# A change to a kernel

A Trainium2 kernel in raw Bass. Each change is traced through the code before it is run; then its result is given, and at the end why.

## The inputs

From the reference program:

~~~python
kernel_name = 'mk_recurrent_d1_jaxref_r4_1a1044'
_drawn_inputs = setup_inputs
def setup_inputs(seed: int=0):
    np.random.seed(seed)
    _w = jnp.asarray
    def _L0_attn_setup():
        import jax, jax.numpy as jnp
        import numpy as np
        BASE_THETA = 0.5
        K_DOP = 0.2
        K_NOR = 0.15
        K_SERO = 0.1
        DIM = 256
        key = jax.random.key(seed)
        ks = jax.random.split(key, 9)
        scale = 1.0 / np.sqrt(DIM)
        x = jax.random.normal(ks[0], (2, 512, DIM), dtype=jnp.float32)
        Wq = jax.random.normal(ks[1], (DIM, DIM), dtype=jnp.float32) * scale
        bq = jnp.zeros((DIM,), dtype=jnp.float32)
        Wk = jax.random.normal(ks[2], (DIM, DIM), dtype=jnp.float32) * scale
        bk = jnp.zeros((DIM,), dtype=jnp.float32)
        Wv = jax.random.normal(ks[3], (DIM, DIM), dtype=jnp.float32) * scale
        bv = jnp.zeros((DIM,), dtype=jnp.float32)
        Wo = jax.random.normal(ks[4], (DIM, DIM), dtype=jnp.float32) * scale
        bo = jnp.zeros((DIM,), dtype=jnp.float32)
        return {'x': x, 'Wq': Wq, 'bq': bq, 'Wk': Wk, 'bk': bk, 'Wv': Wv, 'bv': bv, 'Wo': Wo, 'bo': bo}
    _L0_attn_in = _L0_attn_setup()
    def _L0_ffn_setup():
        import jax, jax.numpy as jnp
        import numpy as np
        B, S, D, E, H = (4, 512, 256, 8, 1024)
        key = jax.random.key(seed)
        ks = jax.random.split(key, 7)
        scale_d = 1.0 / np.sqrt(D)
        scale_h = 1.0 / np.sqrt(H)
        return {'x': jax.random.normal(ks[0], (B, S, D), dtype=jnp.float32), 'Wr': jax.random.uniform(ks[1], (D, E), jnp.float32, -scale_d, scale_d), 'br': jnp.zeros((E,), jnp.float32), 'W1': jax.random.uniform(ks[2], (E, D, H), jnp.float32, -scale_d, scale_d), 'b1': jax.random.uniform(ks[3], (E, H), jnp.float32, -scale_d, scale_d), 'W2': jax.random.uniform(ks[4], (E, H, D), jnp.float32, -scale_h, scale_h), 'b2': jax.random.uniform(ks[5], (E, D), jnp.float32, -scale_h, scale_h)}
    _L0_ffn_in = _L0_ffn_setup()
    _d = {'L0_attn_x': _L0_attn_in['x'], 'L0_attn_Wq': _L0_attn_in['Wq'], 'L0_attn_bq': _L0_attn_in['bq'], 'L0_attn_Wk': _L0_attn_in['Wk'], 'L0_attn_bk': _L0_attn_in['bk'], 'L0_attn_Wv': _L0_attn_in['Wv'], 'L0_attn_bv': _L0_attn_in['bv'], 'L0_attn_Wo': _L0_attn_in['Wo'], 'L0_attn_bo': _L0_attn_in['bo'], 'L0_ffn_Wr': _L0_ffn_in['Wr'], 'L0_ffn_br': _L0_ffn_in['br'], 'L0_ffn_W1': _L0_ffn_in['W1'], 'L0_ffn_b1': _L0_ffn_in['b1'], 'L0_ffn_W2': _L0_ffn_in['W2'], 'L0_ffn_b2': _L0_ffn_in['b2']}
    _x0 = _d['L0_attn_x']
    _d['L0_attn_x'] = jax.random.normal(jax.random.fold_in(jax.random.key(seed), 1), (4, 1024, 256), dtype=_x0.dtype)
    del _x0
    return _d
def setup_inputs(seed=0):
    import zlib
    import numpy as np
    out = dict(_drawn_inputs(seed))
    spreads = {'L0_attn_bq': (0.0, 0.8),
     'L0_attn_bk': (0.0, 0.8),
     'L0_attn_bv': (0.0, 0.8),
     'L0_attn_bo': (0.0, 0.8),
     'L0_ffn_br': (0.0, 0.612)}
    factors = {'L0_attn_Wq': 4.104,
     'L0_attn_Wk': 3.927,
     'L0_attn_Wv': 3.808,
     'L0_attn_Wo': 3.193,
     'L0_ffn_Wr': 3.069,
     'L0_ffn_W1': 3.018,
     'L0_ffn_b1': 8.0,
     'L0_ffn_W2': 2.841,
     'L0_ffn_b2': 8.0}
    for name, (base, spread) in spreads.items():
        noise = np.random.default_rng([zlib.crc32(name.encode()), seed]).standard_normal(out[name].shape)
        drawn = base * np.exp(spread * noise) if base else spread * noise
        out[name] = jnp.asarray(drawn.astype(out[name].dtype))
    for name, factor in factors.items():
        out[name] = (out[name] * factor).astype(out[name].dtype)
    return out
~~~

## The kernel

This version passes the check below. Parts that the changes do not touch are left out, as marked.

~~~python
from contextlib import ExitStack
import concourse.bass as bass
from concourse import mybir
P = 128
F32 = mybir.dt.float32
F32R = mybir.dt.float32r
I32 = mybir.dt.int32
ALU = mybir.AluOpType
ACT = mybir.ActivationFunctionType
X = mybir.AxisListType.X
LN_EPS = 1e-5
BASE_THETA, K_SIGMOID, K_TANH, K_RELU = 0.5, 0.2, 0.15, 0.1
def block_attention_moe(nc, x, Wq, bq, Wk, bk, Wv, bv, Wo, bo, Wr, br, W1, b1, W2, b2, out):
    B, S, D = x.shape
    E, _, H = W1.shape
    DC = D // P
    HC = H // P
    TPB = S // P
    NT = B * TPB
    UNIT = 2 * P
    MAX_UNITS = NT // 2 + E - 1
    HALF = S // 2
# ... lines 23 to 25 left out
    SM = E + 2
# ... lines 27 to 29 left out
    x_rows = x.rearrange("b s d -> (b s) d")
# ... lines 31 to 35 left out
    with ExitStack() as ctx:
        def sb(name, shape, dt=F32):
            return ctx.enter_context(nc.sbuf_tensor(name, shape, dt))
        def sem(name):
            return ctx.enter_context(nc.semaphore(name))
        def view(stack, name, shape, dt=F32):
            return stack.enter_context(nc.sbuf_tensor(name, shape, dt))
        ps = ctx.enter_context(nc.psum_tensor("ps", [P, 8, 512], F32))
        ident = sb("ident", [P, P])
        before = sb("before", [P, P])
        before_r, ones_r = sb("before_r", [P, P], F32R), sb("ones_r", [P, P], F32R)
        ones = sb("ones", [P, P])
# ... lines 48 to 50 left out
        bias_cols = sb("bias_cols", [P, 3 * DC])
        BQ, BK, BV = 0, DC, 2 * DC
        bo_row = sb("bo_row", [1, D])
        br_all = sb("br_all", [P, E])
        kappa = sb("kappa", [P, 1])
        r_col = sb("r_col", [P, DC])
        attn_const = sb("attn_const", [P, D])
        M_hi, M_lo = sb("M_hi", [P, DC, D], F32R), sb("M_lo", [P, DC, D], F32R)
        G_hi, G_lo = sb("G_hi", [P, DC, D], F32R), sb("G_lo", [P, DC, D], F32R)
        R_hi, R_lo = sb("R_hi", [P, DC, SM], F32R), sb("R_lo", [P, DC, SM], F32R)
        small_w = sb("small_w", [P, DC, SM])
# ... lines 62 to 75 left out
        with ExitStack() as rows:
            xn_all = view(rows, "xn_all", [P, NT, D])
# ... lines 78 to 87 left out
        with ExitStack() as ends:
            g_tile, x_tile = view(ends, "g_tile", [P, RING, D]), view(ends, "x_tile", [P, RING, D])
        w1_raw_odd, w2_raw_odd = sb("w1_raw_odd", [P, DC, H]), sb("w2_raw_odd", [P, HC, D])
# ... lines 91 to 97 stand in the diff
            w1_raw_even = view(experts, "w1_raw_even", [P, DC, H])
            w2_raw_even = view(experts, "w2_raw_even", [P, HC, D])
            hidT_h, hidT_l = view(experts, "hidT_h", [P, HC, UNIT], F32R), view(experts, "hidT_l", [P, HC, UNIT], F32R)
        theta = sb("theta", [P, 2, S])
        tanh_s, relu_s = sb("tanh_s", [P, S]), sb("relu_s", [P, S])
# ... lines 103 to 112 left out
        std, rstd, shift = sb("std", [P, NT]), sb("rstd", [P, NT]), sb("shift", [P, NT])
# ... lines 114 to 121 left out
        column_i, column, lane = sb("column_i", [P, NT], I32), sb("column", [P, NT]), sb("lane", [P, NT])
        x0_in = [sem("x0_in0"), sem("x0_in1")]
        x_in = [None] + [sem(f"x_in{b}") for b in range(1, B)]
        small_in, wqk_in, wo_in, wv_in, router_in = (sem("small_in"), sem("wqk_in"), sem("wo_in"), sem("wv_in"),
                                                     sem("router_in"))
# ... lines 127 to 139 stand in the diff
        turned, turned_kept = sem("turned"), sem("turned_kept")
        kept_out, kept_in, xn_out = sem("kept_out"), sem("kept_in"), sem("xn_out")
        logits_done, c_ready = sem("logits_done"), sem("c_ready")
# ... lines 143 to 161 left out
        pv_done, rden_ready, half_s_ready = sem("pv_done"), sem("rden_ready"), sem("half_s_ready")
# ... lines 163 to 167 left out
        chunked = lambda w: w.rearrange("(c p) n -> p c n", p=P)
        pair_of = lambda bank: bank.rearrange("p (i d) -> p i d", d=D)
# ... lines 170 to 185 stand in the diff
        KA = K_SIGMOID / 2
        KT, KR = K_TANH / KA, K_RELU / KA
        assert KR == 1.0
        def halves(weights):
            chunks = weights.shape[1]
            return slice(0, chunks // 2), slice(chunks // 2, chunks)
# ... lines 192 to 199 left out
        def _(sp):
            def load_x(first, count, done):
                sp.dma_start(xn_all[:, first:first + count, :],
# ... lines 203 to 209 stand in the diff
                load_x(b * TPB, TPB, x_in[b])
            def load_w1(e):
                sp.dma_start(raw_of(e)[0][:, :, :], W1[e].rearrange("(c p) n -> p c n", p=P)
                             ).then_inc(w1_in[place_of(e)], 16)
            def load_w2(e):
                sp.dma_start(raw_of(e)[1][:, :, :], W2[e].rearrange("(c p) n -> p c n", p=P)
# ... lines 216 to 219 left out
            def store_xn(b):
                sp.dma_start(xn_rows[b * S:(b + 1) * S, :].rearrange("(i p) d -> p i d", p=P),
                             xn_all[:, b * TPB:(b + 1) * TPB, :]).then_inc(xn_out, 16)
            def store_turned(i):
# ... lines 224 to 234 stand in the diff
            sp.dma_start(sorted_g[NT * P:, :], x_rows[0:MAX_UNITS * UNIT - NT * P, :]).then_inc(tail_filled, 16)
            sp.wait_ge(w1_split, 2)
            load_w1(1)
            sp.wait_ge(w2_split, 2)
            load_w2(1)
            def load_b2(e):
                sp.dma_start(b2_all[e % 2][:, :], b2[e:e + 1, :].to_broadcast([P, D])).then_inc(b2_in, 16)
            def load_turned(b):
                sp.wait_ge(lnT_lo, 4 + 2 * (b - 1))
                sp.wait_ge(kept_out, 16 * 2)
                sp.dma_start(flat_xT(own_xT), kept_xT[b]).then_inc(kept_in, 16)
            def store_g(u, ready):
                sp.wait_ge(g_ready, ready)
                sp.dma_start(sorted_g[bass.ds(u * UNIT, UNIT), :].rearrange("(a p) d -> p a d", p=P), g_sb[:, :, :]
                             ).then_inc(g_stored, 16)
            sp.wait_ge(tokens_ready, 1)
            load_b2(0)
            sp.wait_ge(b2_in, 16)
            sp.wait_ge(pv_done, TPB)
# ... lines 254 to 256 left out
            sp.wait_ge(tail_filled, 16)
            sp.sem_inc(g_stored, 16)
# ... lines 259 to 293 left out
        def _(pool):
# ... lines 295 to 312 left out
            def normalize(tiles):
                for i in tiles:
                    last = nc.gpsimd.tensor_scalar(xn_all[:, i, :], xn_all[:, i, :], rstd[:, i:i + 1],
                                                   shift[:, i:i + 1], ALU.mult, ALU.add)
                last.then_inc(xn_pool, 1)
# ... lines 318 to 323 left out
            def low_w2(e):
                for i, piece in enumerate(halves(w2_hi[0])):
                    pool.wait_ge(w2_high, e * 2 + i + 1)
                    nc.gpsimd.tensor_tensor(w2_lo[e % 2][:, piece, :], raw_of(e)[1][:, piece, :],
# ... lines 328 to 337 stand in the diff
            low_w2(0)
            pool.wait_ge(masks_ready, 6)
# ... lines 340 to 368 left out
            for p, n in enumerate(COMBINED):
# ... lines 370 to 375 left out
                pool.wait_ge(half_s_ready, n + 1)
                pool.wait_ge(g_in[spot], turn * 16)
                nc.gpsimd.tensor_tensor(g_tile[:, spot, :], half, g_tile[:, spot, :], ALU.mult).then_inc(scaled, 1)
                pool.wait_ge(scaled, p + 1)
                pool.wait_ge(xt_in[spot], turn * 16)
                nc.gpsimd.tensor_tensor(g_tile[:, spot, :], g_tile[:, spot, :], x_tile[:, spot, :], ALU.add
# ... lines 382 to 390 stand in the diff
            act.dma_start(br_all[:, :], br.rearrange("(a e) -> a e", a=1).to_broadcast([P, E])).then_inc(router_in, 16)
            act.dma_start(bo_row[:, :], bo.rearrange("(a d) -> a d", a=1)).then_inc(router_in, 16)
            act.wait_ge(zeros_ready, 1)
            nc.scalar.activation(warm[:, 0:1], zeros[:, 0:1], ACT.Sqrt)
            def square_root(group, tiles):
                act.wait_ge(var_ready, group + 1)
                nc.scalar.activation(std[:, tiles], std[:, tiles], ACT.Sqrt).then_inc(std_ready, 1)
            def normalize(tiles):
                for i in tiles:
                    last = nc.scalar.activation(xn_all[:, i, :], xn_all[:, i, :], ACT.Identity,
                                                scale=rstd[:, i:i + 1], bias=shift[:, i:i + 1])
                last.then_inc(xn_act, 1)
            def batch_tiles(b):
                return slice(b * TPB, (b + 1) * TPB)
            def keep_turned(i, q):
# ... lines 406 to 410 left out
                nc.scalar.activation(kept[:, q % 2, (q // 2) * HALF:(q // 2 + 1) * HALF], ps[:, TURN_BANKS[q], :],
                                     ACT.Copy).then_inc(turned_kept, 1)
            def high_u(b, q):
                act.wait_ge(u_done, b * 4 + q + 1)
                m, h, bank = u_job(b, q)
                nc.scalar.activation(u_hi[:, m, h * HALF:(h + 1) * HALF], ps[:, bank, :], ACT.Identity,
                                     bias=r_col[:, m:m + 1]).then_inc(u_high, 1)
# ... lines 418 to 421 left out
            def high_xT(b):
                if b > 1:
                    act.wait_ge(kept_in, 16 * (b - 1))
                else:
                    act.wait_ge(turned_kept, 12)
                act.wait_ge(scores_done, b * TPB * 2)
                for k in range(DC):
                    nc.scalar.activation(xnT_hi[:, k, :], own_xT[:, k, :], ACT.Copy).then_inc(lnT_hi, 1)
            def high_w1(landed, par, raw, pieces):
                wait_apart(act, landed[0], landed[1] * 16)
                for piece in halves(raw)[pieces]:
                    nc.scalar.activation(w1_hi[par][:, piece, :], raw[:, piece, :], ACT.Copy).then_inc(w1_high, 1)
            def high_w2(landed, par, raw, pieces):
                wait_apart(act, landed[0], landed[1] * 16)
                for piece in halves(raw)[pieces]:
                    nc.scalar.activation(w2_hi[par][:, piece, :], raw[:, piece, :], ACT.Copy).then_inc(w2_high, 1)
            both = slice(0, 2)
            def acts(n, h):
                j = n % TPB
                bank, cols = ps[:, S_BANK + 2 * (j % 2) + h, :], slice(h * HALF, (h + 1) * HALF)
                act.wait_ge(scores_done, n * 2 + h + 1)
                nc.scalar.activation(theta[:, j % 2, cols], bank, ACT.Tanh, bias=c_half[:, n:n + 1], scale=0.5)
                nc.scalar.activation(tanh_s[:, cols], bank, ACT.Tanh, bias=c_all[:, n:n + 1]).then_inc(tanhs_done, 1)
# ... lines 445 to 453 left out
            def transposed_high(n):
                if n in ROUTING:
                    act.wait_ge(pT_done, n * 2 + 1)
                    nc.scalar.activation(pT_hi[n % 2][:, 0:TPB // 2, :], blocks_of(ps[:, PT_BANK, :]), ACT.Copy
                                         ).then_inc(pT_hi0, 1)
# ... lines 459 to 476 stand in the diff
                acts(0, h)
            act.wait_ge(G_done, 1)
            nc.scalar.activation(G_hi[:, :, :], pair_of(ps[:, 7, :]), ACT.Copy).then_inc(G_high, 1)
# ... lines 480 to 483 left out
            for q in range(2, 4):
                keep_turned(0, q)
# ... lines 486 to 492 stand in the diff
            exps(1)
            for q in range(2, 4):
                high_v(0, q)
            act.wait_ge(c_ready, 2)
            for n in range(1, TPB):
                if n + 1 < TPB:
                    for h in range(2):
                        if n < 3:
# ... lines 501 to 514 stand in the diff
            for q in range(4):
                high_v(1, q)
            def row_high(u):
                act.wait_ge(rowT_done, u + 1)
                nc.scalar.activation(rowT_h[:, :, :], ps[:, ROW_BANK, :].rearrange("p (c n) -> p c n", c=DC),
                                     ACT.Copy).then_inc(rowT_hi, 1)
# ... lines 521 to 537 left out
            def pick_b1(e):
                nc.scalar.activation(b1_now[:, :], b1_cols[:, bass.ds(e * HC, HC)], ACT.Copy).then_inc(b1_picked, 1)
# ... lines 540 to 606 left out
        def _(pe):
            mm = nc.tensor.matmul
            def product(dst, a_hi, a_lo, b_hi, b_lo, first, last):
# ... lines 610 to 656 stand in the diff
                    if k == DC - 1:
# ... lines 658 to 663 stand in the diff
                bank = ps[:, V_BANKS[b][q], :]
                for i in range(2):
                    cols = slice((2 * q + i) * P, (2 * q + i + 1) * P)
                    for k in range(DC):
                        last = product(bank[:, i * D:(i + 1) * D], xnT_hi[:, k, cols], xnT_lo[:, k, cols],
# ... lines 669 to 692 left out
            def values(n, routed_batch=None, inverted=()):
                for i in range(TPB):
                    if i % 4 == 0:
                        pe.wait_ge(pT_ready, n * 2 + i // 4 + 1)
                    last = product(o_bank(n)[:, 0:VW], pT_hi[n % 2][:, i, :], pT_lo[n % 2][:, i, :],
                                   v_hi[:, i, :], v_lo[:, i, :], i == 0, i == TPB - 1)
                    if i == TPB - 1:
                        last.then_inc(pv_done, 1)
                    if routed_batch is not None:
                        route(routed_batch, i)
                    for t in inverted[i] if inverted else ():
                        invert(t)
            def invert(t):
# ... lines 706 to 708 left out
                last = mm(ps[:, 7, 0:COLUMNS], at_lane[:, t, :], token_at[:, t, :], start=t == 0, stop=t == NT - 1)
                if t == NT - 1:
                    last.then_inc(tokens_placed, 1)
            def turn(i, q):
# ... lines 713 to 719 stand in the diff
                        pe.wait_ge(c_ready, i + 2)
                elif q == 1:
                    if i == 0:
                        pe.wait_ge(c_ready, 2)
                    elif i == 2:
                        pe.wait_ge(half_s_ready, 1)
# ... lines 726 to 742 left out
            def route_0(t):
                if t == 0:
                    pe.wait_ge(R_ready, 1)
                if t == 4:
                    pe.wait_ge(c_ready, 1)
                for k in range(DC):
                    cols = slice(t * P, (t + 1) * P)
                    last = product(ps[:, 6, t * SM:(t + 1) * SM], xnT_hi[:, k, cols], xnT_lo[:, k, cols],
# ... lines 751 to 763 stand in the diff
            pe.wait_ge(bv_ready, 1)
            pe.wait_ge(router_in, 16 * 3)
            for ec in range(DC):
                mm(ps[:, PT_BANK, 0:D], bv_wide[:, ec, :], woT[:, ec, :], start=ec == 0, stop=False)
            mm(ps[:, PT_BANK, 0:D], ones[0:1, :], bo_row[:, :], start=False, stop=True).then_inc(const_done, 1)
# ... lines 769 to 778 left out
            pe.wait_ge(const_kept, 1)
            transposes(0)
            pe.wait_ge(G_ready, 1)
# ... lines 782 to 785 left out
            for n in range(1, TPB - 1):
                turned_batch = n if n < 3 else None
# ... lines 788 to 794 left out
                if n == 3:
                    pe.wait_ge(masks_ready, 2)
                    pe.wait_ge(onehot_ready, 1)
                    mm(ps[:, 7, 0:E * NT], before_r[:, :], onehot[:, :, 1:], start=True, stop=False)
                    mm(ps[:, 7, 0:E * NT], ones_r[:, :], running[:, :, 0:NT], start=False, stop=True)
                    mm(ps[:, 7, E * NT:E * NT + E], ones_r[:, :], running[:, :, NT], start=True, stop=True
                       ).then_inc(ranks_done, 1)
# ... lines 802 to 821 stand in the diff
            pe.wait_ge(v_ready, 4 + 1)
            v_product(1, 2)
            pe.wait_ge(v_ready, 4 + 2)
            v_product(1, 3)
            def turn_rows(u):
                pe.wait_ge(row_in, u * 32 + 32)
                for k in range(DC):
                    for a in range(2):
                        first = (2 * k + a) * P
# ... lines 831 to 833 left out
            def hidden(u, par):
                pe.wait_ge(rowT_ready, u + 1)
                for c in range(HC):
                    cols = slice(c * P, (c + 1) * P)
                    bank = ps[:, HID_BANK + c // 2, c % 2 * UNIT:(c % 2 + 1) * UNIT]
# ... lines 839 to 886 left out
            for b in range(1, B):
# ... lines 888 to 909 left out
                if b + 1 < B:
                    pe.wait_ge(lnT_lo, 4 + DC * (b + 1))
# ... lines 912 to 920 left out
        def _(dve):
            v = nc.vector
            steps = [0]
            def step(ins):
                steps[0] += 1
                ins.then_inc(dve_step, 1)
                dve.wait_ge(dve_step, steps[0])
# ... lines 928 to 930 left out
            flat = lambda a: a[:, :, :].rearrange("p e i -> p (e i)")
            def row_statistics(tiles):
# ... lines 933 to 946 stand in the diff
                                       ).then_inc(scales_ready, 1)
            def low_xT_0(q):
                cols = slice((q // 2) * HALF, (q // 2 + 1) * HALF)
                dve.wait_ge(lnT_hi, q + 1)
                v.tensor_tensor(xnT_lo[:, q % 2, cols], ps[:, q, :], xnT_hi[:, q % 2, cols].bitcast(F32),
                                ALU.subtract).then_inc(lnT_lo, 1)
            def low_xT(b):
                for k in range(DC):
                    dve.wait_ge(lnT_hi, 4 + DC * (b - 1) + k + 1)
                    v.tensor_tensor(xnT_lo[:, k, :], own_xT[:, k, :], xnT_hi[:, k, :].bitcast(F32),
                                    ALU.subtract).then_inc(lnT_lo, 1)
            def low_u(b, q):
                dve.wait_ge(u_high, b * 4 + q + 1)
                m, h, bank = u_job(b, q)
                cols = slice(h * HALF, (h + 1) * HALF)
                v.scalar_tensor_tensor(u_lo[:, m, cols], ps[:, bank, :], r_col[:, m:m + 1],
                                       u_hi[:, m, cols].bitcast(F32), ALU.add, ALU.subtract).then_inc(u_ready, 1)
            def low_v(b, q):
                dve.wait_ge(v_high, b * 4 + q + 1)
                v.tensor_tensor(v_lo[:, 2 * q:2 * q + 2, 0:D], pair_of(ps[:, V_BANKS[b][q], :]),
                                v_hi[:, 2 * q:2 * q + 2, 0:D].bitcast(F32), ALU.subtract).then_inc(v_ready, 1)
            def score_offsets(cols, source):
                step(v.tensor_scalar(c_all[:, cols], source, kappa[:, 0:1], None, ALU.add))
                v.tensor_scalar(c_half[:, cols], c_all[:, cols], 0.5, None, ALU.mult).then_inc(c_ready, 1)
# ... lines 971 to 986 left out
            def transposed_parts(n):
                dve.wait_ge(pT_done, n * 2 + 1)
                bank = [blocks_of(ps[:, PT_BANK + h, :]) for h in range(2)]
                hi, lo = pT_hi[n % 2], pT_lo[n % 2]
                if n not in ROUTING:
                    v.tensor_copy(hi[:, 0:4, :], bank[0]).then_inc(pT_hi0, 1)
                dve.wait_ge(pT_hi0, n + 1)
                v.tensor_tensor(lo[:, 0:4, :], bank[0], hi[:, 0:4, :].bitcast(F32), ALU.subtract).then_inc(pT_ready, 1)
                dve.wait_ge(pT_hi1, n + 1)
                v.tensor_tensor(lo[:, 4:8, :], bank[1], hi[:, 4:8, :].bitcast(F32), ALU.subtract).then_inc(pT_ready, 1)
            def finish(n):
                dve.wait_ge(pv_done, n + 1)
                bank = o_bank(n)
                v.reciprocal(rden[:, n % 2:n % 2 + 1], bank[:, D:D + 1]).then_inc(rden_ready, 1)
# ... lines 1001 to 1008 left out
                v.scalar_tensor_tensor(half, bank[:, 0:D], rden[:, n % 2:n % 2 + 1], attn_const[:, :],
                                       ALU.mult, ALU.add).then_inc(half_s_ready, 1)
            v.memset(ones[:, :], 1.0)
            v.memset(v_hi[:, :, D:D + 1].bitcast(F32), 2.0)
            v.memset(v_hi[:, :, D + 1:VW].bitcast(F32), 0.0)
            v.memset(v_lo[:, :, D:VW].bitcast(F32), 0.0)
            v.memset(onehot[:, :, 0:1].bitcast(F32), 0.0)
# ... lines 1016 to 1075 stand in the diff
            row_statistics(range(2 * TPB, 3 * TPB))
            over_rows = lambda n: br_all[:, :].rearrange("p (a e) -> p a e", a=1).to_broadcast([P, n, E])
            def take_logits(tiles, source):
                count = tiles.stop - tiles.start
                step(v.tensor_tensor(by_token(logits[:, :, tiles]), source[:, :, 0:E], over_rows(count), ALU.add))
            def assign(b):
                now, after = slice(b * TPB, (b + 1) * TPB), slice(b * TPB + 1, (b + 1) * TPB + 1)
# ... lines 1083 to 1089 left out
            def take_turned(i):
                b = TURNED[i]
                dve.wait_ge(logits_done, 3 + i)
                now = slice(b * TPB, (b + 1) * TPB)
# ... lines 1094 to 1098 left out
            v.tensor_scalar(attn_const[:, :], ps[:, PT_BANK, 0:D], 0.5, None, ALU.mult).then_inc(const_kept, 1)
            dve.wait_ge(G_high, 1)
            v.tensor_tensor(G_lo[:, :, :], pair_of(ps[:, 7, :]), G_hi[:, :, :].bitcast(F32), ALU.subtract
                            ).then_inc(G_ready, 1)
            dve.wait_ge(logits_done, 2)
            take_logits(slice(0, TPB), logits_0)
# ... lines 1105 to 1114 stand in the diff
            dve.wait_ge(masks_ready, 3)
            assign(0)
            v.tensor_copy(ones_r[:, :], ones[:, :])
# ... lines 1118 to 1150 left out
            v.tensor_scalar(column[:, :], column_i[:, :], 1.0, None, ALU.mult).then_inc(slot_g_ready, 1)
            v.scalar_tensor_tensor(lane[:, :], column_i[:, :], float(-P), slot_g[:, :], ALU.mult, ALU.add
                                   ).then_inc(lanes_ready, 1)
            def lanes(pieces):
                for q in pieces:
                    some = slice(q * TPB, (q + 1) * TPB)
                    v.tensor_tensor(
                        at_lane[:, some, :],
                        lane[:, some].rearrange("p (i a) -> p i a", a=1).to_broadcast([P, TPB, P]),
                        lane_id[:, :].rearrange("p (a c) -> p a c", a=1).to_broadcast([P, TPB, P]), ALU.is_equal
                    ).then_inc(at_lane_ready, 1)
# ... lines 1162 to 1165 left out
            thetas(6)
            transposed_parts(5)
            dve.wait_ge(masks_ready, 6)
# ... lines 1169 to 1188 stand in the diff
            def row_low(u):
                dve.wait_ge(rowT_hi, u + 1)
                v.tensor_tensor(rowT_l[:, :, :], ps[:, ROW_BANK, :].rearrange("p (c n) -> p c n", c=DC),
                                rowT_h[:, :, :].bitcast(F32), ALU.subtract).then_inc(rowT_ready, 1)
            def hidden_parts(u):
                for j in range(4):
                    now = slice(2 * j, 2 * j + 2)
                    gelu = hid[:, j % 2, :].rearrange("p (c n) -> p c n", c=2)
                    dve.wait_ge(gelu_done, u * 4 + j + 1)
                    v.tensor_copy(hidT_h[:, now, :], gelu).then_inc(hidT_copied, 1)
# ... lines 1199 to 1293 left out
~~~

## The check

Each version is built for the chip and then run in the instruction-level simulator with its race detector on. The run must end, and the outputs must be finite and agree with the reference within bounds. A version can fail by a data race, a semaphore race, a deadlock, NaN or inf, wrong values, a read of memory that it has not written, or a refusal by the build. The simulator fills memory that was never written with NaN and refuses most reads of bytes that still belong to an earlier tile.

## Change 1, to the kernel above

~~~diff
--- before.py
+++ after.py
@@ -91,7 +91,7 @@
         with ExitStack() as constants:
             view(constants, "batch_0_scores", [P, 4 * S])
             wq_raw, wv_raw = view(constants, "wq_raw", [P, DC, D]), view(constants, "wv_raw", [P, DC, D])
-            wk_raw = view(constants, "wk_raw", [P, DC, D + 1])
+            wk_raw = view(constants, "wk_raw", [P, DC, D])
             wo_raw, woT = view(constants, "wo_raw", [P, DC, D]), view(constants, "woT", [P, DC, D])
             bq_wide, bv_wide = view(constants, "bq_wide", [P, DC, P]), view(constants, "bv_wide", [P, DC, P])
         with ExitStack() as experts:
@@ -127,13 +127,14 @@
         masks_ready, pool_step, dve_step = sem("masks_ready"), sem("pool_step"), sem("dve_step")
         zeros_ready, b1_rows_in, tail_filled = sem("zeros_ready"), sem("b1_rows_in"), sem("tail_filled")
         passed = sem("passed")
-        biasT_done, wk_extended, M_done, r_done, woT_done = (sem("biasT_done"), sem("wk_extended"), sem("M_done"),
-                                                             sem("r_done"), sem("woT_done"))
+        biasT_done, bias_kept, M_done, r_done, offsets_done, woT_done = (
+            sem("biasT_done"), sem("bias_kept"), sem("M_done"), sem("r_done"), sem("offsets_done"), sem("woT_done"))
         bv_ready = sem("bv_ready")
         woT_kept, wide_ready, G_done, const_done = (sem("woT_kept"), sem("wide_ready"), sem("G_done"),
                                                     sem("const_done"))
-        M_ready, r_ready, R_ready, G_high, G_ready, const_kept = (sem("M_ready"), sem("r_ready"), sem("R_ready"), sem("G_high"),
-                                                         sem("G_ready"), sem("const_kept"))
+        M_high, M_ready, r_ready, R_ready, G_high, G_ready, const_kept = (
+            sem("M_high"), sem("M_ready"), sem("r_ready"), sem("R_ready"), sem("G_high"), sem("G_ready"),
+            sem("const_kept"))
         var_ready, std_ready, scales_ready = sem("var_ready"), sem("std_ready"), sem("scales_ready")
         xn_act, xn_dve, xn_pool = sem("xn_act"), sem("xn_dve"), sem("xn_pool")
         lnT_done, lnT_hi, lnT_lo = sem("lnT_done"), sem("lnT_hi"), sem("lnT_lo")
@@ -170,16 +171,18 @@
         blocks_of = lambda bank: bank.rearrange("p (c n) -> p c n", n=P)
         S_BANK, PT_BANK, O_BANK = 0, 4, 6
         TURN_BANKS = [7, 6, 7, 6]
-        BIAS_COL, R_COL, KAPPA_COL = D, D + 3 * DC, D + 4 * DC
+        BIAS_COL, R_COL, KAPPA_COL, KEY_COL = D, D + 3 * DC, D + 4 * DC, D + 4 * DC + 1
         LW, B1_COL = E + 1, 2 * P
         HID_BANK, Y_BANK, ROW_BANK = 2, 6, 7
-        U0_BANKS, U_BANKS = [4, 5, 2, 3], [0, 1, 2, 3]
+        U_BANKS = [[4, 5, 2, 3], [1, 2, 3, 0], [0, 1, 2, 3], [0, 1, 2, 3]]
         V_BANKS = [[0, 1, 2, 3], [4, 5, 4, 5], [4, 5, 6, 7], [4, 5, 6, 7]]
         def u_job(b, q):
             if b == 0:
-                return q % 2, q // 2, U0_BANKS[q]
-            return q // 2, q % 2, U_BANKS[q]
+                return q % 2, q // 2, U_BANKS[b][q]
+            return q // 2, q % 2, U_BANKS[b][q]
         def o_bank(n):
+            if n == TPB - 2:
+                return ps[:, S_BANK, :]
             return ps[:, O_BANK + (n % 2 if n >= TPB else 0), :]
         COMBINED = list(range(6)) + [8, 6, 9, 7] + list(range(10, NT))
         place = {n: p for p, n in enumerate(COMBINED)}
@@ -203,7 +206,7 @@
                              x_rows[first * P:(first + count) * P, :].rearrange("(i p) d -> p i d", p=P)
                              ).then_inc(done, 16)
             load_x(0, 4, x0_in[0])
-            sp.dma_start(wq_raw[:, :, :], chunked(Wq)).then_inc(wqk_in, 16)
+            load_x(4, 4, x0_in[1])
             for first, src in ((BQ, bq), (BK, bk), (BV, bv)):
                 sp.dma_start(bias_rows[first:first + DC, :], src.rearrange("(c p) -> c p", p=P)).then_inc(small_in, 16)
             for b in TURNED:
@@ -224,11 +227,11 @@
                 sp.wait_ge(turned_kept, 4 * (i + 1))
                 sp.dma_start(kept_xT[TURNED[i]], flat_xT(passing_xT)).then_inc(kept_out, 16)
             sp.wait_ge(xn_act, 1)
-            sp.wait_ge(xn_dve, 1)
-            sp.wait_ge(xn_pool, 1)
+            sp.wait_ge(xn_dve, 2)
+            sp.wait_ge(xn_pool, 2)
             store_xn(0)
             for i, b in enumerate(TURNED):
-                sp.wait_ge(xn_pool, i + 2)
+                sp.wait_ge(xn_pool, i + 3)
                 store_xn(b)
                 if i < 2:
                     store_turned(i)
@@ -328,10 +331,12 @@
                                             w2_hi[e % 2][:, piece, :].bitcast(F32), ALU.subtract
                                             ).then_inc(w2_split, 1)
             pool.wait_ge(scales_ready, 1)
-            normalize(range(5, TPB))
+            normalize(range(3, 4))
             pool.wait_ge(scales_ready, 2)
+            normalize(range(6, TPB))
+            pool.wait_ge(scales_ready, 3)
             normalize(range(3 * TPB, 4 * TPB))
-            pool.wait_ge(scales_ready, 3)
+            pool.wait_ge(scales_ready, 4)
             normalize(range(2 * TPB, 3 * TPB))
             normalize(range(TPB, 2 * TPB))
             low_w1(0)
@@ -382,9 +387,8 @@
                                         ).then_inc(out_ready, 1)
         @block.scalar
         def _(act):
-            act.dma_start(xn_all[:, 4:TPB, :], x_rows[4 * P:S, :].rearrange("(i p) d -> p i d", p=P)
-                          ).then_inc(x0_in[1], 16)
-            act.dma_start(wk_raw[:, :, 0:D], chunked(Wk)).then_inc(wqk_in, 16)
+            act.dma_start(wq_raw[:, :, :], chunked(Wq)).then_inc(wqk_in, 16)
+            act.dma_start(wk_raw[:, :, :], chunked(Wk)).then_inc(wqk_in, 16)
             act.dma_start(wo_raw[:, :, :], chunked(Wo)).then_inc(wo_in, 16)
             act.dma_start(wv_raw[:, :, :], chunked(Wv)).then_inc(wv_in, 16)
             act.dma_start(small_w[:, :, 0:E], chunked(Wr)).then_inc(router_in, 16)
@@ -459,18 +463,28 @@
                 act.wait_ge(pT_done, n * 2 + 2)
                 nc.scalar.activation(pT_hi[n % 2][:, TPB // 2:, :], blocks_of(ps[:, PT_BANK + 1, :]), ACT.Copy
                                      ).then_inc(pT_hi1, 1)
-            square_root(0, batch_tiles(0))
-            act.wait_ge(scales_ready, 1)
-            normalize(range(3))
-            for q in range(4):
+            def high_M(m):
+                act.wait_ge(M_done, m + 1)
+                nc.scalar.activation(M_hi[:, m, :], ps[:, 4 + m, 0:D], ACT.Copy).then_inc(M_high, 1)
+            def high_xT_0(q):
                 act.wait_ge(lnT_done, q + 1)
                 nc.scalar.activation(xnT_hi[:, q % 2, (q // 2) * HALF:(q // 2 + 1) * HALF], ps[:, q, :],
                                      ACT.Copy).then_inc(lnT_hi, 1)
+            square_root(0, slice(0, 4))
+            act.wait_ge(scales_ready, 1)
+            normalize(range(2))
+            high_M(0)
+            square_root(1, slice(4, TPB))
+            high_M(1)
+            for q in range(3):
+                high_xT_0(q)
             act.wait_ge(r_ready, 1)
             high_u(0, 0)
-            square_root(1, batch_tiles(3))
-            for q in range(1, 4):
+            high_xT_0(3)
+            for q in range(1, 3):
                 high_u(0, q)
+            square_root(2, batch_tiles(3))
+            high_u(0, 3)
             nc.scalar.activation(warm[:, 1:2], zeros[:, 0:1], ACT.Exp)
             act.wait_ge(c_ready, 1)
             for h in range(2):
@@ -486,7 +500,7 @@
             acts(1, 1)
             transposed_high(0)
             nc.scalar.activation(warm[:, 2:3], zeros[:, 0:1], ACT.Sqrt)
-            square_root(2, slice(TPB, 3 * TPB))
+            square_root(3, slice(TPB, 3 * TPB))
             nc.scalar.activation(warm[:, 3:4], zeros[:, 0:1], ACT.Exp)
             for q in range(2):
                 high_v(0, q)
@@ -501,14 +515,18 @@
                             for q in range(2 * h, 2 * h + 2):
                                 keep_turned(n, q)
                         acts(n + 1, h)
+                        if n + 2 == TPB and h == 0:
+                            transposed_high(n)
                     if n == 1:
                         high_w1((w1_in[1], 1), 0, w1_raw_odd, both)
                     if n == 2:
                         high_w2((w2_in[1], 1), 0, w2_raw_odd, both)
-                    transposed_high(n)
+                    if n + 2 < TPB:
+                        transposed_high(n)
+                    else:
+                        high_xT(1)
                     exps(n + 1)
                 else:
-                    high_xT(1)
                     transposed_high(n)
             for q in range(4):
                 high_u(1, q)
@@ -610,47 +628,44 @@
                 mm(dst, a_hi, b_hi, start=first, stop=False)
                 mm(dst, a_hi, b_lo, start=False, stop=False)
                 return mm(dst, a_lo, b_hi, start=False, stop=last)
+            pe.wait_ge(wqk_in, 16 * 2)
+            for m in range(DC):
+                for ec in range(DC):
+                    last = mm(ps[:, 4 + m, 0:D], wq_raw[:, ec, m * P:(m + 1) * P], wk_raw[:, ec, :],
+                              start=ec == 0, stop=ec == DC - 1)
+                last.then_inc(M_done, 1)
             pe.wait_ge(masks_ready, 1)
             pe.wait_ge(small_in, 16 * 3)
             nr = 3 * DC
             nc.tensor.transpose(ps[:, 6, BIAS_COL:BIAS_COL + nr], bias_rows[:, :], ident[0:nr, 0:nr]
                                 ).then_inc(biasT_done, 1)
-            pe.wait_ge(wqk_in, 16 * 2)
-            pe.wait_ge(wk_extended, 1)
-            for m in range(DC):
-                for ec in range(DC):
-                    last = mm(ps[:, 4 + m, 0:D + 1], wq_raw[:, ec, m * P:(m + 1) * P], wk_raw[:, ec, :],
-                              start=ec == 0, stop=ec == DC - 1)
-            last.then_inc(M_done, 1)
-            for m in range(DC):
-                for ec in range(DC):
-                    mm(ps[:, 6, R_COL + m:R_COL + m + 1], wk_raw[:, ec, m * P:(m + 1) * P],
-                       bias_cols[:, BQ + ec:BQ + ec + 1], start=ec == 0, stop=ec == DC - 1)
-            pe.wait_ge(wide_ready, 1)
-            for ec in range(DC):
-                last = mm(ps[:, 6, KAPPA_COL:KAPPA_COL + 1], bq_wide[:, ec, :], bias_cols[:, BK + ec:BK + ec + 1],
-                          start=ec == 0, stop=ec == DC - 1)
-            last.then_inc(r_done, 1)
-            for q in range(4):
+            def turn_0(q):
                 k, i0 = q % 2, (q // 2) * 4
-                if q == 0:
+                if q % 2 == 0:
                     pe.wait_ge(xn_act, 1)
-                    pe.wait_ge(xn_dve, 1)
-                if q == 2:
-                    pe.wait_ge(xn_pool, 1)
+                    pe.wait_ge(xn_dve, q // 2 + 1)
+                    pe.wait_ge(xn_pool, q // 2 + 1)
                 for i in range(4):
                     last = nc.tensor.transpose(ps[:, q, i * P:(i + 1) * P],
                                                xn_all[:, i0 + i, k * P:(k + 1) * P], ident[:, :])
                 last.then_inc(lnT_done, 1)
-            pe.wait_ge(wo_in, 16)
-            for ec in range(DC):
-                for fc in range(DC):
-                    last = nc.tensor.transpose(ps[:, 7, ec * D + fc * P:ec * D + (fc + 1) * P],
-                                               wo_raw[:, fc, ec * P:(ec + 1) * P], ident[:, :])
-            last.then_inc(woT_done, 1)
+            def bias_product(column, weights, bias):
+                for m in range(DC):
+                    for ec in range(DC):
+                        last = mm(ps[:, 6, column + m:column + m + 1], weights[:, ec, m * P:(m + 1) * P],
+                                  bias_cols[:, bias + ec:bias + ec + 1], start=ec == 0, stop=ec == DC - 1)
+                return last
+            def offset_products():
+                pe.wait_ge(wide_ready, 1)
+                for ec in range(DC):
+                    mm(ps[:, 6, KAPPA_COL:KAPPA_COL + 1], bq_wide[:, ec, :], bias_cols[:, BK + ec:BK + ec + 1],
+                       start=ec == 0, stop=ec == DC - 1)
+                bias_product(KEY_COL, wq_raw, BK).then_inc(offsets_done, 1)
             def u_product(b, q, routed=(), inverted=()):
                 m, h, bank = u_job(b, q)
                 for k in range(DC):
+                    if b == 0 and q % 2 == 0:
+                        pe.wait_ge(lnT_lo, q + k + 1)
                     rows, cols = slice(m * P, (m + 1) * P), slice(h * HALF, (h + 1) * HALF)
                     last = product(ps[:, bank, :], M_hi[:, k, rows], M_lo[:, k, rows],
                                    xnT_hi[:, k, cols], xnT_lo[:, k, cols], k == 0, k == DC - 1)
@@ -658,6 +673,10 @@
                         last.then_inc(u_done, 1)
                     for t in routed[k:k + 1]:
                         route_0(t)
+                    if b == 0 and q == 0 and k == 0:
+                        offset_products()
+                    if b == 0 and q == 1:
+                        turn_0(2 + k)
                     for t in inverted[k] if inverted else ():
                         invert(t)
             def v_product(b, q, routed_batch=None):
@@ -713,7 +732,7 @@
                 b = TURNED[i]
                 k, i0 = q % 2, b * TPB + (q // 2) * 4
                 if q == 0:
-                    pe.wait_ge(xn_pool, i + 2)
+                    pe.wait_ge(xn_pool, i + 3)
                     if i == 0:
                         pe.wait_ge(G_ready, 1)
                     else:
@@ -751,13 +770,21 @@
                                    R_hi[:, k, :], R_lo[:, k, :], k == 0, k == DC - 1)
                 if t % 4 == 3:
                     last.then_inc(logits_done, 1)
-            pe.wait_ge(M_ready, 1)
-            pe.wait_ge(lnT_lo, 2)
-            u_product(0, 0, [0, 1])
-            u_product(0, 1, [2, 3])
-            pe.wait_ge(lnT_lo, 4)
-            u_product(0, 2)
-            u_product(0, 3)
+            turn_0(0)
+            turn_0(1)
+            pe.wait_ge(bias_kept, 1)
+            bias_product(R_COL, wk_raw, BQ).then_inc(r_done, 1)
+            pe.wait_ge(M_ready, DC)
+            u_product(0, 0)
+            u_product(0, 1)
+            pe.wait_ge(wo_in, 16)
+            for ec in range(DC):
+                for fc in range(DC):
+                    last = nc.tensor.transpose(ps[:, 7, ec * D + fc * P:ec * D + (fc + 1) * P],
+                                               wo_raw[:, fc, ec * P:(ec + 1) * P], ident[:, :])
+            last.then_inc(woT_done, 1)
+            u_product(0, 2, [0, 1])
+            u_product(0, 3, [2, 3])
             pe.wait_ge(u_ready, 2)
             scores(0)
             pe.wait_ge(woT_kept, 1)
@@ -802,20 +829,22 @@
                 pe.wait_ge(half_s_ready, n - 1)
                 if n < 3:
                     pe.wait_ge(turned_kept, 4 * n + 4)
-                values(n - 1, turned_batch)
+                if n + 2 < TPB:
+                    values(n - 1, turned_batch)
             n = TPB - 1
-            pe.wait_ge(half_s_ready, n - 1)
             pe.wait_ge(b1_rows_in, 16)
             pe.wait_ge(slot_g_ready, 1)
             nc.tensor.transpose(ps[:, 7, B1_COL:B1_COL + E * HC], b1_rows[:, :], ident[0:E * HC, 0:E * HC])
-            values(n - 1, inverted=[[2 * i, 2 * i + 1] for i in range(TPB)])
+            values(n - 2, inverted=[[i] for i in range(TPB)])
+            values(n - 1, inverted=[[TPB + 2 * i, TPB + 2 * i + 1] for i in range(TPB)])
             transposes(n)
             pe.wait_ge(acts_done, n * 2 + 2)
             pe.wait_ge(lnT_lo, 4 + DC)
             for q in range(4):
-                first = 2 * TPB + 4 * q
-                u_product(1, q, inverted=[[first + 2 * k, first + 2 * k + 1] for k in range(DC)])
-            pe.wait_ge(half_s_ready, n)
+                if U_BANKS[1][q] == S_BANK:
+                    pe.wait_ge(half_s_ready, n)
+                first = 3 * TPB + 4 * q
+                u_product(1, q, inverted=[[first + 2 * k, first + 2 * k + 1] for k in range(DC)] if q < 2 else ())
             values(n)
             v_product(1, 0)
             v_product(1, 1)
@@ -933,14 +962,14 @@
                 for i in tiles:
                     last = v.bn_stats(stats[:, i, :], xn_all[:, i, :])
                 return last
-            def variances(first, last_batch):
-                now = slice(first * TPB, (last_batch + 1) * TPB)
-                for i in range(now.start, now.stop):
+            def variances(first, stop):
+                now = slice(first, stop)
+                for i in range(first, stop):
                     last = v.bn_aggr(mean_var[:, i, :], stats[:, i, :])
                 step(last)
                 v.tensor_scalar(std[:, now], mean_var[:, now, 1], LN_EPS, None, ALU.add).then_inc(var_ready, 1)
-            def scales(group, first, last_batch):
-                now = slice(first * TPB, (last_batch + 1) * TPB)
+            def scales(group, first, stop):
+                now = slice(first, stop)
                 dve.wait_ge(std_ready, group + 1)
                 step(v.reciprocal(rstd[:, now], std[:, now]))
                 v.scalar_tensor_tensor(shift[:, now], mean_var[:, now, 0], -1.0, rstd[:, now], ALU.mult, ALU.mult
@@ -1016,60 +1045,64 @@
             v.memset(keep_scan[:, :, :], 1.0)
             step(v.memset(small_w[:, :, E + 1:SM], 0.0))
             step(v.memset(keep_scan[:, :, 0:1], 0.0))
+            def normalize(tiles):
+                for i in tiles:
+                    last = v.tensor_scalar(xn_all[:, i, :], xn_all[:, i, :], rstd[:, i:i + 1], shift[:, i:i + 1],
+                                           ALU.mult, ALU.add)
+                last.then_inc(xn_dve, 1)
+            def low_M(m):
+                dve.wait_ge(M_high, m + 1)
+                v.tensor_tensor(M_lo[:, m, :], ps[:, 4 + m, 0:D], M_hi[:, m, :].bitcast(F32), ALU.subtract
+                                ).then_inc(M_ready, 1)
+            def widened(wide, bias, done):
+                for ec in range(DC):
+                    last = v.tensor_scalar(wide[:, ec, :], ones[:, :], bias_cols[:, bias + ec:bias + ec + 1], None,
+                                           ALU.mult)
+                last.then_inc(done, 1)
+            dve.wait_ge(x0_in[0], 16)
+            step(row_statistics(range(4)))
+            variances(0, 4)
+            dve.wait_ge(x0_in[1], 16)
+            row_statistics(range(4, 6))
+            scales(0, 0, 4)
+            dve.wait_ge(scales_ready, 1)
+            normalize(range(2, 3))
+            step(row_statistics(range(6, TPB)))
+            variances(4, TPB)
+            low_M(0)
+            scales(1, 4, TPB)
+            dve.wait_ge(scales_ready, 2)
+            normalize(range(4, 6))
+            low_M(1)
             dve.wait_ge(biasT_done, 1)
-            step(v.tensor_copy(bias_cols[:, :], ps[:, 6, BIAS_COL:BIAS_COL + 3 * DC]))
-            dve.wait_ge(x0_in[0], 16)
-            row_statistics(range(4))
-            dve.wait_ge(wqk_in, 16 * 2)
-            for ec in range(DC):
-                last = v.tensor_copy(wk_raw[:, ec, D:D + 1], bias_cols[:, BK + ec:BK + ec + 1])
-            last.then_inc(wk_extended, 1)
-            dve.wait_ge(x0_in[1], 16)
-            step(row_statistics(range(4, TPB)))
-            variances(0, 0)
-            for ec in range(DC):
-                last = v.tensor_scalar(bq_wide[:, ec, :], ones[:, :], bias_cols[:, BQ + ec:BQ + ec + 1], None, ALU.mult)
-            last.then_inc(wide_ready, 1)
-            scales(0, 0, 0)
-            dve.wait_ge(scales_ready, 1)
-            for i in range(3, 5):
-                last = v.tensor_scalar(xn_all[:, i, :], xn_all[:, i, :], rstd[:, i:i + 1], shift[:, i:i + 1],
-                                       ALU.mult, ALU.add)
-            last.then_inc(xn_dve, 1)
-            dve.wait_ge(M_done, 1)
-            for m in range(DC):
-                last = v.tensor_copy(M_hi[:, m, :], ps[:, 4 + m, 0:D])
-            step(last)
-            for m in range(DC):
-                last = v.tensor_tensor(M_lo[:, m, :], ps[:, 4 + m, 0:D], M_hi[:, m, :].bitcast(F32), ALU.subtract)
-            last.then_inc(M_ready, 1)
-            dve.wait_ge(router_in, 16 * 3)
-            for m in range(DC):
-                last = v.tensor_copy(small_w[:, m, E:E + 1], ps[:, 4 + m, D:D + 1])
+            v.tensor_copy(bias_cols[:, :], ps[:, 6, BIAS_COL:BIAS_COL + 3 * DC]).then_inc(bias_kept, 1)
+            dve.wait_ge(bias_kept, 1)
+            widened(bq_wide, BQ, wide_ready)
+            for q in range(2):
+                low_xT_0(q)
             dve.wait_ge(r_done, 1)
             v.tensor_copy(r_col[:, :], ps[:, 6, R_COL:R_COL + DC]).then_inc(r_ready, 1)
-            step(v.tensor_copy(kappa[:, :], ps[:, 6, KAPPA_COL:KAPPA_COL + 1]))
-            for q in range(2):
-                low_xT_0(q)
+            dve.wait_ge(router_in, 16 * 3)
+            dve.wait_ge(offsets_done, 1)
+            v.tensor_copy(kappa[:, :], ps[:, 6, KAPPA_COL:KAPPA_COL + 1])
+            step(v.tensor_copy(small_w[:, :, E], ps[:, 6, KEY_COL:KEY_COL + DC]))
             step(v.tensor_copy(R_hi[:, :, :], small_w[:, :, :]))
             v.tensor_tensor(R_lo[:, :, :], small_w[:, :, :], R_hi[:, :, :].bitcast(F32), ALU.subtract
                             ).then_inc(R_ready, 1)
             for q in range(2, 4):
                 low_xT_0(q)
-            for ec in range(DC):
-                last = v.tensor_scalar(bv_wide[:, ec, :], ones[:, :], bias_cols[:, BV + ec:BV + ec + 1], None, ALU.mult)
-            last.then_inc(bv_ready, 1)
+            for q in range(2):
+                low_u(0, q)
+            widened(bv_wide, BV, bv_ready)
             dve.wait_ge(woT_done, 1)
             v.tensor_copy(woT[:, :, :], ps[:, 7, :].rearrange("p (c f) -> p c f", c=DC)).then_inc(woT_kept, 1)
             dve.wait_ge(x_in[3], 16)
             step(row_statistics(range(3 * TPB, 4 * TPB)))
-            variances(3, 3)
+            variances(3 * TPB, 4 * TPB)
             logits_0 = ps[:, 6, 0:TPB * SM].rearrange("p (i s) -> p i s", s=SM)
-            for q in range(2):
-                low_u(0, q)
             dve.wait_ge(logits_done, 1)
             score_offsets(slice(0, 4), logits_0[:, 0:4, E])
-            scales(1, 3, 3)
+            scales(2, 3 * TPB, 4 * TPB)
             for q in range(2, 4):
                 low_u(0, q)
             dve.wait_ge(x_in[2], 16)
@@ -1105,10 +1138,10 @@
             score_offsets(slice(4, TPB), logits_0[:, 4:TPB, E])
             dve.wait_ge(x_in[1], 16)
             step(row_statistics(range(TPB, 2 * TPB)))
-            variances(1, 2)
+            variances(TPB, 3 * TPB)
             thetas(1)
             transposed_parts(0)
-            scales(2, 1, 2)
+            scales(3, TPB, 3 * TPB)
             for q in range(4):
                 low_v(0, q)
             take_turned(0)
@@ -1169,20 +1202,22 @@
             dve.wait_ge(turned, 3 * 4)
             dve.wait_ge(xn_out, 16 * B)
             dve.wait_ge(lanes_ready, 1)
-            lanes(range(0, 2))
             finish(4)
+            lanes(range(0, 3))
+            transposed_parts(6)
             thetas(7)
-            transposed_parts(6)
-            lanes(range(2, 4))
             finish(5)
             low_xT(1)
+            lanes(range(3, 4))
             transposed_parts(7)
             finish(6)
-            for q in range(4):
+            for q in range(2):
                 low_u(1, q)
             dve.wait_ge(tokens_placed, 1)
             v.tensor_copy(b1_cols[:, :], ps[:, 7, B1_COL:B1_COL + E * HC])
             v.tensor_copy(sorted_token[:, :], ps[:, 7, 0:COLUMNS]).then_inc(tokens_ready, 1)
+            for q in range(2, 4):
+                low_u(1, q)
             finish(TPB - 1)
             for q in range(4):
                 low_v(1, q)
~~~

### Trace

**Step 1. Hunks in order.**
- `wk_raw` shrinks to `[P, DC, D]`.
- Semaphores: `wk_extended` goes. `bias_kept`, `offsets_done` and `M_high` arrive.
- `KEY_COL = D + 4*DC + 1`. `U_BANKS` becomes per batch, with batch 1 on `[1,2,3,0]`. `o_bank(TPB-2)` becomes bank 0.
- SP loads x tiles 4..7. The Wq load moves to the scalar queue. The `xn_dve` and `xn_pool` thresholds become 2, 2 and `i + 3`.
- Pool normalizes tile 3, then 6..7, then batches 3, 2, 1.
- ACT gains `high_M` and `high_xT_0`, the square-root groups become 0..3, and the tail order changes.
- PE: M product first, `turn_0`, `bias_product`, `offset_products` inside `u_product(0,0)`, woT transposes later, `values` deferred at the tail.
- DVE: statistics in two halves, `low_M`, bias and offset copies reordered, tail reordered.

**Step 2. Normalization counts.** With DC=2 and TPB=8, batch 0 is covered by ACT tiles 0,1, DVE tile 2 (`xn_dve` 1), Pool tile 3 (`xn_pool` 1), DVE 4,5 (`xn_dve` 2) and Pool 6,7 (`xn_pool` 2). `turn_0(0)` waits 1/1/1 and `turn_0(2)` waits 1/2/2, matching `q // 2 + 1`. Batches 3, 2, 1 bring `xn_pool` to 3, 4, 5, and both `turn` and the stores wait `i + 3`. `scales_ready` 1..4 follows groups (0,4), (4,8), batch 3, batches 1 and 2; Pool waits 3 and 4 in that order. The counts agree.

**Step 3. M path.** PE writes banks 4 and 5, one `M_done` each. ACT `high_M(m)` waits `M_done` m+1; DVE `low_M(m)` waits `M_high` m+1. PE waits `M_ready` DC before `u_product(0,0)` restarts bank 4. While DVE reads bank 4, ACT may read bank 5, a different bank. Ordered.

**Step 4. Does the opening deadlock?** ACT blocks in `high_M(0)`, which needs only `M_done`, and then in `square_root(1)`, which needs `var_ready` 2. DVE issues `variances(4, TPB)` before `low_M(0)`, so that is met. `high_xT_0(2)` needs `lnT_done` 3 from `turn_0(2)` inside `u_product(0,1)`, which needs `lnT_lo` 2. DVE gives that after `lnT_hi` 2, which ACT increments before trip q=2. `u_product(0,2)` needs `lnT_lo` 3 and 4, and `route_0(0)` needs `R_ready`. DVE reaches `R_ready` after `offsets_done`, which PE increments after the k=0 product of q=0. `square_root(2)` needs `var_ready` 3, which follows `woT_done`, and PE passes that before q=2. No cycle.

**Step 5. Banks 2 and 3.** `turn_0(2)` and `turn_0(3)` write banks 2 and 3. `u_product(0,2)` starts bank 2 after `lnT_lo` 3, meaning DVE has read it, and bank 3 restarts after `lnT_lo` 4. Closed by `pe.wait_ge(lnT_lo, q + k + 1)`.

**Step 6. Bank 6.** Columns in use: bias 256..261, R 262..263, kappa 264, key 265..266, logits 0..79. All lie in the same bank on all 128 partitions. Who reads it, and does PE wait for each reader?
- The bias transpose is read by DVE, then `bias_kept`; PE waits `bias_kept` before the R product. Ordered.
- The R product increments `r_done`. DVE reads it by `v.tensor_copy(r_col[:, :], ps[:, 6, R_COL:R_COL + DC]).then_inc(r_ready, 1)`.
- The next PE write to bank 6 is `offset_products()`, after k=0 of `u_product(0,0)`.

PE's waits between `r_done` and that write are `M_ready` 2, `lnT_lo` 1 and `wide_ready` 1. In DVE order: `low_M(1)` gives `M_ready` 2, `widened(bq_wide...)` gives `wide_ready`, `low_xT_0(0)` gives `lnT_lo` 1, `low_xT_0(1)` gives `lnT_lo` 2, and only then come the `r_done` wait and the `r_col` copy. All three PE waits are met by instructions in front of the copy. `r_ready` is waited on by ACT alone in the printed lines, and the `lnT_lo` 2 wait at k=1 comes after `offset_products()` and also precedes the copy.

So nothing orders the matmul writes to columns 264..266 against the DVE read of columns 262..263.

**Step 7. Is that really a conflict?** The columns differ, so `r_col` receives no changed bytes. But the Trainium skill's PSUM page says a TensorE write and a VectorE read of one bank and quadrant at the same time is a `PSUM_COLLISION` even at disjoint columns, and that guards must go by bank. The kernel follows that elsewhere: `route_0(4)` waits `c_ready` 1 though it writes only columns beyond those DVE reads. The two accesses are also close in time: after `lnT_lo` 1, PE runs three 512-column matmuls and then the kappa matmuls, while DVE runs one 512-column subtract and then the copy. Before the change R and kappa shared one `r_done` after every write, so this window is new.

**Step 8. Later bank 6 accesses.** The kappa and key copies precede `R_ready`, and `route_0(0)` waits on it. Ordered. `small_w[:, :, E]` is written from key columns after `router_in`; its value, Wq blocks against bk, equals the old extra column.

**Step 9. Tail.** PE at n=6 skips `values(5)`; `values(n - 2)` then runs it, inverting t=0..7. `values(6)` inverts 8..23 and `u_product(1,0..1)` inverts 24..31, so every t is placed once. DVE gives `lanes(0..2)` before `transposed_parts(6)`, and `lanes(3)` after `low_xT(1)`, whose `lnT_hi` comes from ACT's `high_xT(1)`, issued before `exps(7)`. `transposed_parts(6)` gets `transposed_high(6)` between the two halves of `acts(7)`. `thetas(7)` then lets `exps(7)` go on. No cycle appears.

`values(6)` writes bank 0 after `pT_ready` 13, which follows the acts of tile 6. `u_product(1,3)` restarts bank 0 after `half_s_ready` 7, that is `finish(6)`. `values(7)` reuses bank 6 after that same wait, so `finish(5)` is past. The batch 1 scores need bank 0 free of `low_u(1,3)`: DVE issues that before `low_v(1,0)`, and PE's `pe.wait_ge(v_ready, 4 + 1)` covers it. The inner waits of `transposes` and `invert` are left out.

**Step 10. Weighing.** Counts, progress and values hold on the printed lines. The remaining fault is step 6: PE's kappa and key matmuls into bank 6 beside DVE's `r_col` read, ordered by no semaphore. If only overlapping bytes counted, the version would pass; by bank it is expected to be reported as a race early in the run.

Verdict before the run: it fails with a data race (chance of passing: 30 in 100).

### Result

The version failed with a data race.

~~~text
PsumBankConflict: PSUM bank conflict (core 0): PE WRITE(ps) and the earlier DVE READ(ps) both use PSUM bank 6, partitions 0-31, and nothing orders them: the earlier instruction is DVE instruction #41 and engine PE is only synchronized with DVE instructions through #39.
Prior Instruction I-5187 : DVE TensorCopy wait:S[r_done]>=1 out=[dt.float32@r_col_set:[[2, 128], [1, 2]]] in=[dt.float32@ps_set+3334:[[4096, 128], [1, 2]]]  update:S[r_ready]++1
Current Instruction I-2202 :  PE Matmult wait:S[wide_ready]>=1 out=[dt.float32@ps_set+3336:[[4096, 128], [1, 1]]] in=[dt.float32@bias_cols_set+2:[[6, 128], [1, 1]], dt.float32@bq_wide_set:[[256, 128], [1, 128]]] start_tensor_calc=True stop_tensor_calc=False tile_size=(128, 128) tile_position=(0, 0) 
~~~

## Trying a fix

Step 6 found this fault: PE's kappa matmul (column 264, offset 3336) meets DVE #41, the `r_col` read at 3334, in bank 6. PE is synchronized only through #39. A repair can make `offset_products()` wait for `r_ready`, covering both kappa and key writes.

~~~diff
--- before.py
+++ after.py
@@ -658,4 +658,5 @@
             def offset_products():
                 pe.wait_ge(wide_ready, 1)
+                pe.wait_ge(r_ready, 1)
                 for ec in range(DC):
                     mm(ps[:, 6, KAPPA_COL:KAPPA_COL + 1], bq_wide[:, ec, :], bias_cols[:, BK + ec:BK + ec + 1],
~~~

The wait orders DVE's `r_col` read before every kappa and key matmul. DVE reaches that read after `lnT_lo` 2 and `r_done`; both depend only on PE work issued before `offset_products()`, so no cycle arises. `r_ready` is raised once and keeps its count. Later bank 6 writes wait for `R_ready`. The remaining risk is a second fault in the rearranged tail or in left-out waits, which the early stop hid. Chance of passing: 82 in 100.

The patched version passed the check.

The pass confirms that `pe.wait_ge(r_ready, 1)` closes the fault and that the tail, which the early stop had hidden, holds in the check; the version was not run on a chip. It is a cure. It gives up the overlap of the kappa and key matmuls with `low_xT_0(1)` and the `r_col` copy. Issuing `widened(bq_wide, BQ, wide_ready)` behind that copy would likewise order them; that was not run.

## Why change 1 failed

The deciding rule is the Trainium skill's PSUM page: guard PSUM by bank and quadrant, not by address. The check applies the same rule.

In the original kernel one `last.then_inc(r_done, 1)` followed the R and kappa matmuls, and PE's next write to the bank, `route_0(0)`, waited for `R_ready`, which follows the copy.

A chip would be exposed too: the page reports `PSUM_COLLISION` and mostly wrong reads even at disjoint columns, whenever the two accesses overlap in time. That overlap was not run.

The trace in hindsight. Step 6 decided it, and step 7 supplied the bank rule. Both hold. The result settles the doubt that steps 7 and 10 left, whether disjoint columns of one bank count as a conflict.

The failing run stops at the first kappa matmul, so it does not settle the progress and value claims of steps 2, 4, 8 and 9. The patched version keeps all those lines, adds one wait and passes, so they hold there in the simulator. Step 9 rests partly on the left-out inner waits of `transposes` and `invert`, and says so; the order in `TURNED`, used in step 2, is left out too.

To carry over. When a change splits one PSUM completion into two, so that the consumer reads the first part while PE goes on to write the second into the same bank and quadrant, check that the second write is ordered after that read, even where the columns are disjoint. PE may wait on a semaphore which that read, or a later compute instruction of its engine, increments, or on one that another engine increments after such a wait of its own. The same holds for any two engines on one bank and quadrant.
